# A change to a kernel

A Trainium2 kernel in Tile. Each change is traced through the code before it is run; then its result is given, and at the end why.

## The kernel

This version passes the check below. Parts that the changes do not touch are left out, as marked.

~~~python
from contextlib import ExitStack
import concourse.bass as bass
import concourse.tile as tile
from concourse import mybir
from concourse.bass import ds
from concourse.masks import make_identity
from concourse._compat import with_exitstack
F32 = mybir.dt.float32
I32 = mybir.dt.int32
BF16 = mybir.dt.bfloat16
F8 = mybir.dt.float8e4
AF = mybir.ActivationFunctionType
# ... lines 13 to 18 left out
P = 128
T = (N + P - 1) // P
NP = T * P
LAST = N - (T - 1) * P
D = 128
HID = 64
H = 8
HD = D // H
FF = 512
CH = (E + P - 1) // P
U = 17
GS = 3
NG = (U + GS - 1) // GS
WB, WF = 3, 3
VW = U + WB + WF
EW = VW * P
RC = (CH + P - 1) // P
CP = RC * P
# ... lines 37 to 43 left out
GT = 7
XB = 7
XW = D + H
HV = HD + 1
BIG = 1.0e30
FAR = 255.0
LN_EPS = 1e-5
SM_EPS = 1e-16
@with_exitstack
def gnn_kernel(ctx, tc, a, out):
    nc = tc.nc
    V, S, GP, PE, SY = nc.vector, nc.scalar, nc.gpsimd, nc.tensor, nc.sync
    PSUM = bass.MemoryType.PSUM
    dram = ctx.enter_context(tc.tile_pool(name="dram", bufs=1, space=bass.MemoryType.DRAM))
    const = ctx.enter_context(tc.tile_pool(name="const", bufs=1))
    psp = tc.tile_pool(name="ps", bufs=2, space=PSUM)
    ps_now = psp.__enter__(), {"mm": 2, "b": 2, "t": 2, "h": 2}
    src_e = dram.tile([EP, 1], F32, name="src_e")
    ew_e = dram.tile([EP, 1], F32, name="ew_e")
    dst_e = dram.tile([EP, 1], F32, name="dst_e")
# ... lines 64 to 69 stand in the diff
    last_d = dram.tile([T, 5, EW], BF16, name="last_d")
    ewf_d = dram.tile([3, CP * P], BF16, name="ewf_d")
    first_d = dram.tile([1, (CP + 16) * P], BF16, name="first_d")
    xd = dram.tile([NP, D], F32, name="xd")
    x2d = dram.tile([NP, 2 * D], F32, name="x2d")
    st_d = dram.tile([T, P, VW * P], F8, name="st_d")
    se_d = dram.tile([T, P, VW * P], F8, name="se_d")
    t1 = dram.tile([NP, HID + 2], F32, name="t1")
    t2 = dram.tile([NP, D + 2], F32, name="t2")
    tq = dram.tile([NP, 3 * D], BF16, name="tq")
    tkv = dram.tile([NP, D + XW], F32, name="tkv")
    ts_ = dram.tile([NP, D], F32, name="ts_")
    th = dram.tile([NP, D + 1], F32, name="th")
    ident = const.tile([P, P], F32, name="ident")
    make_identity(nc, ident)
    ones = const.tile([P, P], F32, name="ones")
# ... lines 86 to 89 left out
    GP.iota(jslot_i, pattern=[[1, K]], base=0, channel_multiplier=0)
# ... lines 91 to 93 left out
    GP.iota(nid_i, pattern=[[P, T]], base=0, channel_multiplier=1)
# ... lines 95 to 105 left out
    NOV = const.tile([1, 1], I32, name="NOV")
# ... lines 107 to 109 left out
    def psum(shape, tag, name):
        pool, banks = ps_now
        return pool.tile(shape, F32, tag=tag, name=name, bufs=banks[tag])
    def load(name, shape, src):
        w = const.tile(shape, F32, name="w_" + name)
        SY.dma_start(w, src)
        return w
    def mat(name):
        return load(name, list(a[name].shape), a[name])
# ... lines 119 to 122 left out
    def row(name):
        n = a[name].shape[0]
        return load(name, [P, n], a[name].partition_broadcast(P))
    w1x = const.tile([P, HID + 2], F32, name="w1x")
    w2x = const.tile([HID, D + 2], F32, name="w2x")
    avs = {}
    for wx, cols, n in ((w1x, HID, "1"), (w2x, D, "2")):
        S.dma_start(wx[:, :cols], a["L0_gnn_W" + n])
        avs[n] = const.tile([cols, 2], F32, name="av" + n)
        for i, c in enumerate(("src", "dst")):
            S.dma_start(avs[n][:, i:i + 1],
                        a[f"L0_gnn_a_{c}{n}"].rearrange("(p o) -> p o", o=1))
    work = ctx.enter_context(tc.tile_pool(name="work", bufs=2))
    epool = tc.tile_pool(name="edges", bufs=1)
    ep = epool.__enter__()
    rd_ = ep.tile([T, EW + 2], F32, name="raw_d")
    dd = ep.tile([P, RC * P + 1], F32, name="dd")
    sd = ep.tile([P, RC * P], F32, name="sd")
    ed_ = ep.tile([P, RC * P], F32, name="ed_")
    def rows_of(out, src, step, at, n):
        m = out.shape[1]
        lo = -(-max(0, -at) // step)
# ... lines 145 to 162 stand in the diff
    GP.iota(rd_i[0:1, :k], pattern=[[1, k]], base=-k, channel_multiplier=0)
    k = E - (U * P * (T - 1) - WB * P - 1)
    GP.iota(rd_i[96:, k:], pattern=[[1, EW + 2 - k]], base=4 * NP, channel_multiplier=0)
    GP.memset(dd_i[0:1, 0:1], -1)
    k = E - (P - 1) * RC * P
# ... lines 168 to 177 stand in the diff
        x = xp.tile([P, GT, D], F32, name="x_in", bufs=XB)
        n = min(GT, T - 1 - t0)
        SY.dma_start(x[:, :n, :],
                     a["x"][t0 * P:(t0 + n) * P, :].rearrange("(t p) c -> p t c", p=P))
        if n < GT:
            V.memset(x[:, n, :], 0.0)
            SY.dma_start(x[:LAST, n, :], a["x"][(T - 1) * P:N, :])
        return x
    def three(pool, x, shape, name):
        parts = []
        for i in range(3):
            b = pool.tile(shape, BF16, name=f"{name}b{i}")
            S.copy(b, x)
            parts.append(b)
            if i < 2:
                V.tensor_tensor(x, x, b, ALU.subtract)
        return parts
    def square(pool, x, shape, name):
# ... lines 196 to 198 left out
        hi = pool.tile(shape, BF16, name=name + "hi")
        S.copy(hi, i)
        yield
        lo = pool.tile(shape, BF16, name=name + "lo")
        V.tensor_tensor(lo, i, hi, ALU.subtract)
        yield
        return hi, lo
    blocks = dst_e[0:E, :].rearrange("(b w) o -> b (w o)", w=W)
    def lower(pool, first, target, n, name):
        j1 = pool.tile([n, NB], F32, name=name + "j1")
        nblk = pool.tile([n, 1], F32, name=name + "nb")
        V.tensor_scalar(j1, first[:n, :], target, None, op0=ALU.is_lt, op1=ALU.add,
                        accum_out=nblk)
        blk = pool.tile([n, 1], F32, name=name + "bk")
        V.tensor_scalar(blk, nblk, -1.0, 0.0, op0=ALU.add, op1=ALU.max)
# ... lines 214 to 216 left out
        GP.indirect_dma_start(out=db, out_offset=None, in_=blocks,
# ... lines 218 to 220 left out
        V.tensor_scalar(j2, db, target, None, op0=ALU.is_lt, op1=ALU.add, accum_out=within)
        r = pool.tile([n, 1], F32, name=name + "rw")
        V.scalar_tensor_tensor(r, blk, float(W), within, op0=ALU.mult, op1=ALU.add)
# ... lines 224 to 229 left out
    def chunks(out, x, on):
        o = out.rearrange("p (r b) -> p r b", b=RC)
        for b0 in range(0, RC, 4):
            n = min(4, RC - b0)
# ... lines 234 to 238 left out
    def small_rows(rp):
        ni_ = rp.tile([1, P], I32, name="ni_")
        GP.iota(ni_, pattern=[[1, P]], base=0, channel_multiplier=0)
# ... lines 242 to 245 left out
        hi, lo = yield from square(rp, n_, [1, P], "n2")
        o1 = rp.tile([1, P], BF16, name="o1")
        V.memset(o1, 1.0)
        for k, x in enumerate((hi, lo, m2, o1, o1)):
            SY.dma_start(nf_d[k:k + 1, :], x)
        SY.dma_start(NF, nf_d)
    def weight_rows(pool):
        n = RC * P // 4
# ... lines 254 to 277 left out
    def in_order(wp):
        V.tensor_copy(dd, dd_i)
        yield
        falls = wp.tile([P, RC * P], BF16, name="falls")
        nf = wp.tile([P, 1], F32, name="nf")
        V.scalar_tensor_tensor(falls, dd[:, 1:], 0.0, dd[:, :RC * P], op0=ALU.add, op1=ALU.is_lt,
                               accum_out=nf)
        yield
        V.tensor_copy(sd, sd_i)
# ... lines 287 to 289 left out
        V.tensor_copy(rd_, rd_i)
        V.tensor_scalar_min(unsorted, pf[:1, :1], 1.0)
        yield
        pad_i = wp.tile([1, EP - CP * P], I32, name="pad_i")
        GP.iota(pad_i, pattern=[[1, EP - CP * P]], base=5 * NP, channel_multiplier=0)
        pad = wp.tile([1, EP - CP * P], F32, name="pad")
        V.tensor_copy(pad, pad_i)
        zero = wp.tile([1, EP - CP * P], F32, name="zero")
        GP.memset(zero, 0.0)
        for d, x, y in ((dst_e, dd[:, 1:], pad), (src_e, sd, zero), (ew_e, ed_, zero)):
            SY.dma_start(flat(d), x)
            SY.dma_start(d[CP * P:EP, :].rearrange("(p f) o -> p (f o)", p=1), y)
            yield
    def from_lists():
        k = WB * P + 1
        SY.dma_start(rd_[0:1, k:], dst_e[0:EW + 2 - k, :].rearrange("(p f) o -> p (f o)", p=1))
        at1 = dst_e[U * P - k:U * P - k + 1, :]
        SY.dma_start(rd_[1:, :], bass.AP(at1.tensor, at1.offset, [[U * P, T - 1], [1, EW + 2]]))
        SY.dma_start(sd, flat(src_e))
        SY.dma_start(dd[0:1, 1:], dst_e[0:RC * P, :].rearrange("(p f) o -> p (f o)", p=1))
# ... lines 310 to 315 stand in the diff
        SY.dma_start(first_d[:, 0:P], zb[:, :P])
        SY.dma_start(first_d[:, (CP + 1) * P:], zb)
        none = wp.tile([1, T], I32, name="none")
        GP.memset(none, 0)
# ... lines 320 to 336 stand in the diff
        tid = wp.tile([T, 1], I32, name="tid")
        GP.iota(tid, pattern=[[0, 1]], base=0, channel_multiplier=1)
        tn = wp.tile([P, 1], F32, name="tn")
        V.tensor_copy(tn, tn_i)
        tn1 = wp.tile([P, 1], F32, name="tn1")
        V.tensor_scalar_mul(tn1, tn, -1.0)
        tn2 = wp.tile([P, 1], F32, name="tn2")
        V.tensor_scalar_add(tn2, tn, float(P))
        yield
        w = rd_[:, 1:EW + 1]
        eq = wp.tile([T, EW - P], BF16, name="eq")
        long_ = wp.tile([T, 1], F32, name="long_")
        V.scalar_tensor_tensor(eq, w[:, P:], 0.0, w[:, :EW - P], op0=ALU.add, op1=ALU.is_equal,
                               accum_out=long_)
        yield
        f = wp.tile([T, 2], F32, name="f")
# ... lines 353 to 360 left out
        flag = wp.tile([1, T], F32, name="flag")
        V.tensor_copy(flag, p2[:1, :T])
        zr = wp.tile([1, T], F32, name="zr")
        V.memset(zr, 0.0)
        ord_ = wp.tile([1, T], F32, name="ord_")
        V.tensor_tensor_scan(ord_, flag, zr, 0.0, op0=ALU.add, op1=ALU.add)
        V.tensor_copy(NOV, ord_[:, T - 1:T])
        at = wp.tile([1, T], F32, name="at")
        V.scalar_tensor_tensor(at, flag, -float(2 * T), ord_, op0=ALU.mult, op1=ALU.add)
# ... lines 370 to 377 left out
        at_i = wp.tile([T, 1], I32, name="at_i")
        V.tensor_copy(at_i, p3[:T, 0:1])
        GP.indirect_dma_start(out=list_d, in_=tid, in_offset=None,
# ... lines 381 to 384 left out
        yield from chunks(IDX, sd, V.tensor_copy)
        ch = wp.tile([P, RC * P], F32, name="ch")
        V.tensor_tensor(ch, dd[:, 1:], dd[:, :RC * P], ALU.not_equal)
        yield
        yield from chunks(FIRST, ch, S.copy)
        m = wp.tile([P, RC * P], BF16, name="m")
# ... lines 391 to 394 left out
        V.tensor_scalar(dl, w, tn1[:T, :], FAR, op0=ALU.add, op1=ALU.min)
        V.tensor_scalar_max(dl, dl, -1.0)
        yield
        xb = wp.tile([T, EW], BF16, name="xb")
        S.copy(xb, dl)
        SY.dma_start(feat_d[:, 2, :], xb)
        hi, lo = yield from square(wp, dl, [T, EW], "q")
        for k, y in ((3, hi), (4, lo)):
# ... lines 403 to 405 left out
    def before_gat1(dp, t0, x):
        at = slice(t0, t0 + GT)
        st = dp.tile([P, GT, V.BN_STATS_DIM], F32, name="st")
        for j in range(GT):
            V.bn_stats(st[:, j, :], x[:, j, :])
        yield
        mv = dp.tile([P, GT, V.BN_AGGR_DIM], F32, name="mv")
        for j in range(GT):
# ... lines 414 to 421 left out
        pm = psum([P, 512], "h", "pm")[:, :GT * (HID + 2)].rearrange("p (t c) -> p t c", t=GT)
        for j0, n in ((0, 4), (4, GT - 4)):
            h = dp.tile([P, 4, D], F32, name="h")
            for j in range(n):
                t = t0 + j0 + j
# ... lines 427 to 439 left out
        r = dp.tile([P, GT, HID + 2], F32, name="r")
        V.memset(r[:, :, HID:HID + 1], 1.0)
        S.copy(r[:, :, :HID], pm[:, :, :HID])
        V.tensor_copy(AM[:, at, :], pm[:, :, HID:])
        yield
        V.tensor_copy(r[:, :, HID + 1:], AM[:, at, 0:1])
        SY.dma_start(t1[t0 * P:(t0 + GT) * P, :].rearrange("(t p) c -> p t c", p=P), r)
# ... lines 447 to 451 left out
        V.scalar_tensor_tensor(MX, e0, 0.2, e0, op0=ALU.mult, op1=ALU.max)
# ... lines 453 to 456 left out
            V.tensor_copy(ADX[:, :, i, :], am)
            if i < 2:
                V.tensor_tensor(am, am, ADX[:, :, i, :], ALU.subtract)
    def run(gens, every, also):
        gens, live, more, turn = iter(gens), [], True, 0
        while more or live or also:
            if more and turn % every == 0:
                g = next(gens, None)
                more = g is not None
                if more:
                    live.append(g)
            live = [g for g in live if next(g, live) is not live]
            also = [g for g in also if next(g, also) is not also]
            turn += 1
    unsorted = const.tile([1, 1], I32, name="unsorted")
# ... lines 472 to 478 stand in the diff
        SY.dma_start(wqkv[:, i * D:(i + 1) * D], a["L1_gnn_W" + c])
        SY.dma_start(brow[:, i * D:(i + 1) * D], line(a["L1_gnn_b" + c]))
    b01, b02 = row("L0_gnn_b1"), row("L0_gnn_b2")
    wskip, wo = mat("L1_gnn_Wskip"), mat("L1_gnn_Wo")
    wf1 = mat("L1_gnn_Wf1")
    wf2 = load("wf2", [P, FF // P, D], a["L1_gnn_Wf2"].rearrange("(k p) c -> p k c", p=P))
    bskip = col("L1_gnn_bskip")
    bf1 = load("bf1", [P, FF // P], a["L1_gnn_bf1"].rearrange("(k p) -> p k", p=P))
    bo = load("bo", [1, D], line(a["L1_gnn_bo"]))
    SY.dma_start(brow[:, 4 * D:], line(a["L1_gnn_bf2"]))
    g1, bn1, g2, bn2 = col("L1_gnn_g1"), col("L1_gnn_b1"), row("L1_gnn_g2"), row("L1_gnn_b2")
    wres = const.tile([P, D], F32, name="wres")
    wd = load("wd", [P, D], a["L2_gnn_Wm"][0:D, :])
    ws = load("ws", [P, D], a["L2_gnn_Wm"][D:2 * D, :])
    bm = row("L2_gnn_bm")
# ... lines 494 to 499 left out
    with tc.tile_pool(name="prepared", bufs=1) as wp, tc.tile_pool(name="before", bufs=3) as dp:
        def fold(wx, rows_, cols, n):
# ... lines 502 to 504 left out
            wt = wp.tile([cols, rows_], F32, name="wt" + n)
# ... lines 506 to 512 left out
        def folds():
            for _ in range(40):
                yield
            yield from fold(w2x, HID, D, "2")
# ... lines 517 to 521 left out
            wt = wp.tile([P, D], F32, name="wst")
# ... lines 523 to 527 left out
            V.tensor_add(wres, pv, ident)
            pv = psum([P, P], "mm", "pv")
            PE.matmul(pv[:1, :], bskip, wo, start=True, stop=True)
            yield
            V.tensor_add(brow[:, 3 * D:4 * D], pv[:1, :], bo)
            yield
        for _ in fold(w1x, P, HID, "1"):
            pass
        def others():
            for _ in range(4):
                yield
            yield from in_order(wp)
            yield from prepared(wp)
        def tiles():
            for i in range(T // GT):
                if 2 <= i < T // GT - XB + 2:
# ... lines 544 to 551 stand in the diff
        with tc.tile_pool(name="prep", bufs=1) as pp:
            n_over = nc.values_load(NOV[0:1, 0:1], min_val=0, max_val=T)
            with tc.For_i(0, n_over) as i:
                t = nc.values_load(LIST[0:1, ds(i, 1)], min_val=0, max_val=T - 1)
                db = pp.tile([SP_, SF], F32, name="db")
                SY.dma_start(db, dst_e[0:E, :].rearrange("(p f) o -> p (f o)", p=SP_))
                fb = pp.tile([SP_, SF // W], F32, name="fb")
                V.tensor_copy(fb, db.rearrange("p (b w) -> p b w", w=W)[:, :, 0])
                SY.dma_start(firsts_d.rearrange("(p b) o -> p (b o)", p=SP_), fb)
                first = pp.tile([P, NB], F32, name="first")
                SY.dma_start(first, firsts_d.rearrange("b o -> (b o)").partition_broadcast(P))
                tg = pp.tile([P, 1], F32, name="tg")
                V.tensor_copy(tg, nid[:, ds(t, 1)])
                r0 = lower(pp, first, tg, P, "pa")
                tg1 = pp.tile([P, 1], F32, name="tg1")
                V.tensor_scalar_add(tg1, tg, 1.0)
# ... lines 568 to 570 left out
                V.tensor_copy(ROWG[:, ds(t, 1)], r0)
                V.tensor_copy(DEGG[:, ds(t, 1)], dg)
# ... lines 573 to 578 left out
                V.tensor_scalar(NCH[0:1, ds(i, 1)], mxi, K.bit_length() - 1, None,
                                op0=ALU.arith_shift_right)
    def w_(shape, name, bufs=None):
        return work.tile(shape, F32, name=name, bufs=bufs)
    def norm(src, rs, nm):
        st = w_([P, V.BN_STATS_DIM], "st")
        V.bn_stats(st, src)
# ... lines 586 to 595 left out
        S.activation(h, x, AF.Relu, bias=NM[:, t:t + 1], scale=RS[:, t:t + 1])
        return h
    def pre(t, x):
        yield from norm(x, RS[:, t:t + 1], NM[:, t:t + 1])
# ... lines 600 to 602 left out
    def features(src, t, c=D):
        x = w_([P, c], "x", 4)
        if src is not a["x"] or t < T - 1:
            SY.dma_start(x, src[rows(t), :])
        else:
            V.memset(x, 0.0)
            SY.dma_start(x[:LAST, :], src[t * P:N, :])
        return x
    def transposed(src, cols=D):
        pt = psum([P, 512], "mm", "pt")
        PE.transpose(pt[:cols, :P], src, ident)
        yield
        o = w_([P, P], "tp", bufs=4)
# ... lines 616 to 627 left out
    def rows(t):
        return slice(t * P, (t + 1) * P)
    def gat_begin(t, hT, wx, c, table):
# ... lines 631 to 637 left out
        SY.dma_start(table[rows(t), :], r[:, :c + 2])
# ... lines 639 to 650 left out
    def gat_end(r, c, bias):
# ... lines 652 to 655 left out
        V.scalar_tensor_tensor(o[:, :c], r[:, :c], z, bias, op0=ALU.mult, op1=ALU.add)
        return o[:, :c]
    def after_gat1(t, r, x):
        o = gat_end(r, HID, b01)
        S.activation(o, o, AF.Relu)
        yield
        oT = yield from transposed(o, HID)
        yield from gat_begin(t, oT, w2x, D, t2)
    def after_gat2(t, r, x):
# ... lines 665 to 668 left out
        SY.dma_start(x2d[rows(t), :], xx)
        yield
        hT = yield from transposed((yield from pre(t, xx[:, :D])))
# ... lines 672 to 678 left out
        r = w_([P, D + XW], "kv")
# ... lines 680 to 683 left out
        SY.dma_start(tkv[rows(t), :], r)
# ... lines 685 to 690 left out
        SY.dma_start(tq[rows(t), :], q3)
    def after_attn(t, r, x):
# ... lines 693 to 714 left out
        yield from norm(po, rs, nm)
        y = w_([P, D], "y")
        S.activation(y, po, AF.Identity, bias=nm, scale=rs)
# ... lines 718 to 739 left out
        yield from norm(p2, rs2, nm2)
        u = w_([P, D], "u")
        S.activation(u, p2, AF.Identity, bias=nm2, scale=rs2)
# ... lines 743 to 745 left out
        SY.dma_start(xd[rows(t), :], u)
        hT = yield from transposed((yield from pre(t, u)))
# ... lines 748 to 752 left out
        SY.dma_start(ts_[rows(t), :], r)
    def after_max(t, r, x):
        yield
        hT = yield from transposed(act_norm(t, x))
# ... lines 757 to 762 left out
        has = w_([P, 1], "has")
# ... lines 764 to 766 left out
        gT = yield from transposed(g)
# ... lines 768 to 780 left out
        SY.dma_start(xd[rows(t), :], x)
        yield
        yield from norm(x, RS[:, t:t + 1], NM[:, t:t + 1])
# ... lines 784 to 786 left out
        SY.dma_start(th[rows(t), :], h3)
    def after_sum(t, r, x):
# ... lines 789 to 793 left out
        V.scalar_tensor_tensor(o, r[:, :D], z, x, op0=ALU.mult, op1=ALU.add)
# ... lines 795 to 799 left out
    def listed(table, c, begin, chunk, wid, ew=False, dt=F32):
        with tc.tile_pool(name="loop", bufs=1) as lp, tc.tile_pool(name="edge", bufs=1) as ed:
            acc = lp.tile([P, XW], F32, name="l_acc")
# ... lines 803 to 811 left out
            res = lp.tile([P, XW], F32, name="l_res")
            st = {"acc": acc, "m": m, "s": s, "ad": adt, "q": qt, "q3": q3, "h": hr, "deg": deg, "ed": ed,
                  "res": res}
            n_over = nc.values_load(NOV[0:1, 0:1], min_val=0, max_val=T)
            with tc.For_i(0, n_over) as i:
                t = nc.values_load(LIST[0:1, ds(i, 1)], min_val=0, max_val=T - 1)
                n = nc.values_load(NCH[0:1, ds(i, 1)], min_val=0, max_val=E // K + 1)
                end = begin(t, st)
                V.tensor_copy(at, ROWG[:, ds(t, 1)])
                V.tensor_copy(deg, DEGG[:, ds(t, 1)])
                V.tensor_copy(rem, deg)
                with tc.For_i(0, n):
                    pos = lp.tile([P, K], F32, name="l_pos")
                    V.tensor_scalar(pos, jslot, at, float(E - 1), op0=ALU.add, op1=ALU.min)
                    pos_i = lp.tile([P, K], I32, name="l_pos_i")
                    V.tensor_copy(pos_i, pos)
                    def fetch(src, name):
                        f = lp.tile([P, K], F32, name=name)
                        for j in range(K):
                            GP.indirect_dma_start(
                                out=f[:, j:j + 1], out_offset=None, in_=src,
                                in_offset=bass.IndirectOffsetOnAxis(ap=pos_i[:, j:j + 1], axis=0))
                        return f
                    idf = fetch(src_e, "l_idf")
                    idx = lp.tile([P, K], I32, name="l_idx")
                    V.tensor_copy(idx, idf)
                    if ew:
                        st["ew"] = fetch(ew_e, "l_ew")
                    g = ed.tile([P, K, c], dt, name="l_g")
                    for j in range(K):
                        GP.indirect_dma_start(
                            out=g[:, j, :], out_offset=None, in_=table,
                            in_offset=bass.IndirectOffsetOnAxis(ap=idx[:, j:j + 1], axis=0))
                    mk = ed.tile([P, K], F32, name="mk")
                    V.tensor_scalar(mk, jslot, rem, None, op0=ALU.is_lt)
                    ng = ed.tile([P, K], F32, name="ng")
                    V.tensor_scalar(ng, mk, BIG, -BIG, op0=ALU.mult, op1=ALU.add)
                    chunk(g, mk, ng, st)
# ... lines 850 to 856 stand in the diff
            SY.dma_start(h[:, :c + 2], table[ds(t * P, P), :])
            V.tensor_copy(ad, AD[:, ds(t, 1)])
            V.tensor_copy(acc[:, :c], h[:, :c])
            V.memset(s[:, 0:1], 1.0)
            V.tensor_copy(m[:, 0:1], MX[:, ds(t, 1)])
            def end():
                V.tensor_copy(res[:, :c], acc[:, :c])
                V.tensor_copy(res[:, c:c + 1], s[:, 0:1])
            return end
        def chunk(g, mk, ng, st):
            m, s, acc, ad, ed = (st["m"][:, 0:1], st["s"][:, 0:1], st["acc"][:, :c], st["ad"],
                                 st["ed"])
            e = ed.tile([P, K], F32, name="e")
            V.tensor_scalar(e, g[:, :, c + 1], ad, None, op0=ALU.add)
            V.scalar_tensor_tensor(e, e, 0.2, e, op0=ALU.mult, op1=ALU.max)
            V.tensor_add(e, e, ng)
# ... lines 873 to 884 left out
            V.scalar_tensor_tensor(s, s, corr, cs, op0=ALU.mult, op1=ALU.add)
# ... lines 886 to 889 left out
            V.scalar_tensor_tensor(acc, acc, corr, red[:, :c], op0=ALU.mult, op1=ALU.add)
        listed(table, c + 2, begin, chunk, c + 1)
    def attn_listed():
        def begin(t, st):
            SY.dma_start(st["q3"], tq[ds(t * P, P), :])
# ... lines 895 to 897 left out
            def end():
                V.tensor_copy(st["res"], st["acc"])
            return end
        def chunk(g, mk, ng, st):
# ... lines 902 to 920 left out
            red = ed.tile([P, XW], F32, name="redh")
# ... lines 922 to 925 left out
        listed(tkv, D + XW, begin, chunk, XW)
    def plain_listed(table, c, init, ew, chunk):
        def begin(t, st):
            V.memset(st["acc"], init)
            def end():
                V.tensor_copy(st["res"][:, :D], st["acc"][:, :D])
                V.tensor_copy(st["res"][:, D:D + 1], st["deg"])
# ... lines 933 to 936 left out
    def max_chunk(g, mk, ng, st):
        acc, ew, ed = st["acc"][:, :D], st["ew"], st["ed"]
        for j in range(K):
            V.scalar_tensor_tensor(g[:, j, :], st["ww"], ew[:, j:j + 1], g[:, j, :],
                                   op0=ALU.mult, op1=ALU.add)
# ... lines 942 to 958 left out
    def one_hot(out, pm):
        S.activation(out, pm[:, :out.shape[1], :], AF.Relu, scale=-1.0, bias=ones[:, 0:1],
# ... lines 961 to 971 left out
    RG = 4
    RU = RG * NG
    def last_rows(pool):
        tn_i = pool.tile([T, 1], I32, name="tn_i", bufs=1)
        V.tensor_scalar(tn_i, nid_i[:T, 0:1], -P, None, op0=ALU.mult)
        tn1 = pool.tile([T, 1], F32, name="tn1", bufs=1)
# ... lines 978 to 980 left out
        o1 = pool.tile([T, n], BF16, name="lo1", bufs=1)
        V.memset(o1, 1.0)
        for c0 in range(0, EW, n):
            n = min(n, EW - c0)
            rd_ = pool.tile([T, 4 * P + 1], F32, name="lrd")
            k = max(0, WB * P - c0)
            if k:
                V.memset(rd_[0:1, :k], -1.0)
            if k < n + 1:
                e0 = c0 + k - WB * P
                SY.dma_start(rd_[0:1, k:n + 1],
                             dst_e[e0:e0 + n + 1 - k, :].rearrange("(p f) o -> p (f o)", p=1))
            at1 = dst_e[(U - WB) * P + c0:(U - WB) * P + c0 + 1, :]
# ... lines 994 to 997 left out
            lst = pool.tile([T, 4 * P], F32, name="lst")[:, :n]
            V.tensor_tensor(lst, rd_[:, 1:n + 1], rd_[:, :n], ALU.not_equal)
            yield
            dl = pool.tile([T, 4 * P], F32, name="ldl")[:, :n]
            V.tensor_scalar(dl, rd_[:, :n], tn1, FAR, op0=ALU.add, op1=ALU.min)
            yield
            V.tensor_scalar(dl, dl, -1.0, -FAR, op0=ALU.max, op1=ALU.add)
            yield
            V.tensor_tensor(dl, dl, lst, ALU.mult)
            yield
            V.tensor_scalar_add(dl, dl, FAR)
            yield
            xb = pool.tile([T, 4 * P], BF16, name="lxb")[:, :n]
            S.copy(xb, dl)
            hi, lo = yield from square(pool, dl, [T, n], f"lq{n}")
# ... lines 1013 to 1018 stand in the diff
        tail, e2_last = (0, 0, 0), None
        banks = {}
        source, width = None, D
        made, whole = True, True
        def __init__(self):
            self.rhs, self.gs, self.f, self.fa, self.x, self.n0 = {}, {}, {}, {}, {}, {}
            self.st, self.se, self.acc = {}, {}, {}
        def load(self, u):
            yield
        def load2(self, u):
            yield
        def x_load(self, t):
            if self.source is not None:
                self.x[t] = features(self.source, t, self.width)
            yield
        def gather(self, u, i):
            c, n = groups_of(u)[i]
            g = self.pool.tile([P, GS, self.wid], self.dt, name="g", bufs=self.bufs)
            for j in range(n):
                k = u * U + c + j
                GP.indirect_dma_start(
# ... lines 1040 to 1057 left out
        def batches(self, t):
            ws = [w for w in range(VW) if 0 <= t * U + w - WB < CH]
            return [ws[i:i + 4] for i in range(0, len(ws), 4)]
        def batch(self, t, b, n):
# ... lines 1062 to 1066 left out
            if self.whole:
                se = self.pool.tile([P, 4, P], F32, name="sef", bufs=3)[:, :len(ws), :]
# ... lines 1069 to 1074 left out
            yield
            if not self.whole:
                se = self.se[t][:, at, :]
            if self.made:
                S.copy(se, self.se[t][:, at, :])
            else:
                one_hot(se, pm)
            if not self.whole and b == n - 1:
                SY.dma_start(se_d[t], self.se[t].rearrange("p w n -> p (w n)"))
            yield
            for j, w in enumerate(ws):
                x, i = self.rhs[t * U + w - WB]
                m = x.shape[2]
                PE.matmul(acc[:, :m], se[:, j, :], x[:, i, :], start=(b == 0 and j == 0),
                          stop=(b == n - 1 and j == len(ws) - 1))
            yield
# ... lines 1091 to 1097 stand in the diff
            yield from post(t, r, self.x.pop(t, None))
        def listed_too(self, t, r):
            w = self.wids
            V.copy_predicated(r[:, :w], FLAG[:, t:t + 1].to_broadcast([P, w]), self.gt[:, :w])
        def summed(self, acc, w):
            r = self.pool.tile([P, XW], F32, name="r")
            if self.whole:
                S.copy(r[:, :w], acc[:, :w])
                yield
            else:
                r3 = self.pool.tile([P, 2, XW], F32, name="r3")
                S.copy(r3[:, :, :w], acc[:, w:3 * w].rearrange("p (i c) -> p i c", i=2))
                yield
                V.tensor_add(r[:, :w], acc[:, :w], r3[:, 0, :w])
                V.tensor_add(r[:, :w], r[:, :w], r3[:, 1, :w])
            return r
    def edge_pass(name, table, wid, dt, wids, work_of, post, extra=()):
        nonlocal ps_now
        w = work_of
        with tc.tile_pool(name=name, bufs=2) as pool, \
                tc.tile_pool(name="ps_" + name, bufs=1, space=PSUM) as pp, tc.manual_schedule():
            ps_now, w.pool, w.table, w.wid, w.dt, w.wids = (pp, w.banks), pool, table, wid, dt, wids
            cal = {}
            def at(r, rank, g):
                cal.setdefault(r, []).append((rank, g))
            for u in range(T):
                r0 = u * RU
                at(r0 - RU, 0, w.load(u))
                at(r0 + RU - 4 - w.tail[0] * (u == T - 1), 0, w.load2(u))
                for i, _ in enumerate(groups_of(u)):
                    at(r0 - RU + i * RG, 0, w.gather(u, i))
                    at(r0 + i * RG, 5, w.e1(u, i))
                    if w.e2_at is not None:
                        e2_at = w.e2_at if u < T - 2 else w.e2_last or w.e2_at
                        at(r0 + e2_at[i] - w.tail[0] * (u == T - 1), 4, w.e2(u, i))
                if w.chain_at is not None:
                    at(r0 + w.chain_at - w.tail[0] * (u == T - 1), 3, w.chain(u))
                n = len(w.batches(u))
                rt = r0 + w.tile_at
                loads = rt - RU
                rt -= w.tail[1] * (u == T - 2) + w.tail[2] * (u == T - 1)
                at(min(loads, rt + RU - 9 - 3 * (n - 1) - 2), 0, w.tile_load(u))
                at(rt, 0, w.x_load(u))
                for b in range(n):
                    at(rt + RU - 9 - 3 * (n - 1 - b), 2, w.batch(u, b, n))
                at(rt + RU - 4, 1, w.ends(u, post))
            for g in extra:
                at(0, 1, g(pool))
            live, r = [], min(cal)
            while live or cal:
                live += cal.pop(r, [])
                live.sort(key=lambda g: g[0])
                live = [g for g in live if next(g[1], live) is not live]
                r += 1
    def nodes_of(pool, u):
        f = pool.tile([5, EW], BF16, name="fe", bufs=2)
        SY.dma_start(f[:, :U * P], feat_d[u, :, WB * P:(WB + U) * P])
        if u > 0:
            SY.dma_start(f[:, U * P:(U + WF) * P], feat_d[u - 1, :, (WB + U) * P:])
        if u + 1 < T:
            SY.dma_start(f[:, (U + WF) * P:], feat_d[u + 1, :, :WB * P])
        return f
    def spread(u, f, sts, c, n, each):
        todo = [(u, c, c, n)]
        if u > 0 and c < WF:
            todo.append((u - 1, c, U + c, min(n, WF - c)))
        lo = max(c, U - WB)
        if u + 1 < T and lo < c + n:
            todo.append((u + 1, lo, U + WF + lo - (U - WB), c + n - lo))
        pm = {}
        lag = 0 if f is None else 2
        for i in range(len(todo) + lag):
# ... lines 1170 to 1174 left out
            if lag and 1 <= i <= len(todo):
                _, _, at, m = todo[i - 1]
# ... lines 1177 to 1188 left out
    def logits(pool, k, h, u):
        g = -(-U // k)
        lg = pool.tile([P, k, g + 2, h], F32, name="lg", bufs=4)
# ... lines 1192 to 1206 left out
    def node_max(pool, lg, n0, k, h, pb):
# ... lines 1208 to 1211 left out
        def forward():
            s0, n, lt = todo
            V.tensor_tensor_scan(fw[:, s0 * P:(s0 + n) * P], n0[:, s0 * P:(s0 + n) * P],
                                 lt[:r, :n, :].rearrange("p j e -> p (j e)"),
                                 fw[:, s0 * P - 1:s0 * P] if s0 else 0.0,
                                 op0=ALU.add, op1=ALU.max)
# ... lines 1218 to 1231 left out
        V.tensor_tensor_scan(bw[:, ::-1], n0[:, P + 1:w + 1][:, ::-1], fw[:, P:][:, ::-1], 0.0,
                             op0=ALU.add, op1=ALU.max)
# ... lines 1234 to 1247 left out
    class gat(Pass):
        chain_at, e2_at, tile_at = RU + 5, range(RU + 13, 2 * RU + 1, 2), 2 * RU
        def __init__(self, c, source=None):
# ... lines 1251 to 1256 left out
            self.lg, self.am, self.p, self.lo, self.hs = {}, {}, {}, {}, {}
# ... lines 1258 to 1267 left out
        def e1(self, u, i):
# ... lines 1269 to 1283 left out
            yield from spread(u, self.f[u], self.st[u], c0, n, each)
            S.copy(lg[:, 0, 1 + c0:1 + c0 + n, :], self.gs[u, i][:, :n, c + 1:c + 2])
            if c0 + n - 1 == last:
                if not self.made:
                    SY.dma_start(st_d[u], self.st[u].rearrange("p w n -> p (w n)"))
                am = self.am[u] = pool.tile([P, U, 2], F32, name="am", bufs=3)
                n = last + 1
                V.tensor_reduce(am[:, :n, :],
                                ex[:, :6 * n].rearrange("p (c s v) -> p c v s", s=3, v=2),
                                AX.X, ALU.add)
            yield
        def chain(self, u):
# ... lines 1296 to 1301 left out
            pb = yield from node_max(pool, lg, self.n0[u], 1, 1, ps_)
            ml = pool.tile([P, 2, U], F32, name="ml")
            V.tensor_tensor(ml[:, 0, :n], am[:, :n, 0], pb[:, 0, :n, 0], ALU.add)
            V.tensor_tensor(ml[:, 1, :n], am[:, :n, 0], lg[:, 0, 1:1 + n, 0], ALU.add)
# ... lines 1306 to 1314 left out
            lo = self.lo[u] = pool.tile([P, U, 2], F32, name="lo")
            fi = FIRST[:, u * U:u * U + n]
            V.tensor_mul(lo[:, :n, 0], p[:, 1, :n], fi)
            S.copy(lo[:, :n, 1], fi)
            yield
        def e2(self, u, i):
            pool, c, w = self.pool, self.c, self.w
            c0, m = groups_of(u)[i]
            if self.whole:
                xs = pool.tile([P, GS, w], F32, name="xf", bufs=14)
# ... lines 1325 to 1329 left out
            if self.whole:
                S.copy(x[:, :, c + 1:], self.lo[u][:, c0:c0 + m, :])
            else:
                yield
                S.copy(x[:, :, c + 1:], self.lo[u][:, c0:c0 + m, :])
                xs = pool.tile([P, GS, 3 * w], BF16, name="xs", bufs=12)
                yield from split_in_place(xs[:, :m, :], x, w)
# ... lines 1337 to 1339 left out
        def tile_load(self, t):
            yield from super().tile_load(t)
            hs = self.hs[t] = self.pool.tile([P, self.c + 2], F32, name="hs_", bufs=3)
            SY.dma_start(hs, self.table[rows(t), :])
            yield
        def result(self, t, acc):
            pool, c, w = self.pool, self.c, self.w
            r = yield from self.summed(acc, w)
# ... lines 1348 to 1350 left out
            V.scalar_tensor_tensor(r[:, :c + 1], self.hs[t][:, :c + 1], corr, r[:, :c + 1],
                                   op0=ALU.mult, op1=ALU.add)
            self.listed_too(t, r)
            return r
    class attn(Pass):
        bufs, source, width = 17, x2d, 2 * D
        chain_at, tile_at = RU + 7, 2 * RU + 2
        e2_at = [RU + 15 + r for r in (0, 2, 4, 6, 7, 11)]
        tail, e2_last = (11, 12, 29), range(RU + 15, RU + 21)
# ... lines 1360 to 1363 left out
        def load(self, u):
            self.st[u] = self.node_hots(u)
            for t in (u, u + 1):
                if t < T and t not in self.q:
                    self.q[t] = self.pool.tile([P, 3 * D], BF16, name="q", bufs=5)
                    SY.dma_start(self.q[t], tq[rows(t), :])
# ... lines 1370 to 1373 left out
        def e1(self, u, i):
# ... lines 1375 to 1380 left out
            def each(k, t, st, first, stop):
                if first:
                    qe.append(by4("qe", "qe"))
# ... lines 1384 to 1386 left out
            yield from spread(u, None, self.st[u], c0, n, each)
# ... lines 1388 to 1391 left out
        def chain(self, u):
# ... lines 1393 to 1397 left out
            pb = yield from node_max(pool, lg, self.n0[u], 3, H, ps_)
# ... lines 1399 to 1404 left out
        def e2(self, u, i):
# ... lines 1406 to 1409 left out
            xs = pool.tile([P, GS, XW], F32, name="xf", bufs=14)
# ... lines 1411 to 1414 left out
        def result(self, t, acc):
            r = yield from self.summed(acc, XW)
            self.listed_too(t, r)
            return r
    class maximum(Pass):
        feats, bufs, source, made = last_d, 20, xd, False
# ... lines 1421 to 1425 left out
        def load(self, u):
            pool = self.pool
            e0, n = u * U * P, chunks_of(u) * P
            w = self.w[u] = pool.tile([9, U * P], BF16, name="w", bufs=3)
            for i in range(3):
                SY.dma_start(w[3 * i:3 * i + 3, :n], ewf_d[:, e0:e0 + n])
            n0 = self.n0[u] = pool.tile([P, U * P], BF16, name="n0", bufs=3)
            SY.dma_start(n0[:, :n], first_d[0, P + e0:P + e0 + n].partition_broadcast(P))
            yield
        def e1(self, u, i):
# ... lines 1436 to 1445 left out
            fm = pool.tile([P, GS, P], F32, name="fm", bufs=4)
            V.tensor_tensor_scan(fm[:, :m, :].rearrange("p j e -> p (j e)"), self.n0[u][:, cols],
                                 pg, self.prev, op0=ALU.add, op1=ALU.max)
# ... lines 1449 to 1454 left out
            ft = pool.tile([P, GS, D + 1], F32, name="xf", bufs=12)
# ... lines 1456 to 1460 left out
        def result(self, t, acc):
            r = yield from self.summed(acc, D + 1)
            self.listed_too(t, r)
            return r
    class total(maximum):
        bufs, made = 24, True
# ... lines 1467 to 1473 left out
                self.rhs[u * U + c0 + j] = self.gs[u, i], j
            yield
    some_r = nc.values_load(some[0:1, 0:1], min_val=0, max_val=T + 1)
    with tc.If(some_r > 0):
        unsorted_r = nc.values_load(unsorted[0:1, 0:1], min_val=0, max_val=1)
        with tc.If(unsorted_r > 0):
            sort_edges(tc, a, dram, psum, ident, None, src_e, ew_e, dst_e)
            from_lists()
            with tc.tile_pool(name="again", bufs=1) as wp:
                none = wp.tile([1, T], I32, name="none_")
                V.memset(none, 0)
                SY.dma_start(list_d.rearrange("(p t) c -> p (t c)", p=1), none)
                for _ in prepared(wp):
                    pass
        places()
# ... lines 1489 to 1495 stand in the diff
    edge_pass("attn", tkv, D + XW, F32, XW, attn(), after_attn)
    with tc.tile_pool(name="wwp", bufs=1) as wp:
        ww = wp.tile([P, D], F32, name="ww")
        SY.dma_start(ww, a["L2_gnn_Wm"][2 * D, :].partition_broadcast(P))
        def with_ww(g, mk, ng, st):
            st["ww"] = ww
            max_chunk(g, mk, ng, st)
        plain_listed(ts_, D, -BIG, True, with_ww)
    edge_pass("max", ts_, D, F32, D + 1, maximum(), after_max)
    plain_listed(th, D + 1, 0.0, False, sum_chunk)
    edge_pass("sum", th, D + 1, F32, D + 1, total(), after_sum)
def sort_edges(tc, a, dram, psum, ident, tri, src_e, ew_e, dst_e):
    nc = tc.nc
    V, S, G, PE, SY = nc.vector, nc.scalar, nc.gpsimd, nc.tensor, nc.sync
    B = SP_
    cnt_d = dram.tile([NP, 1], F32, name="cnt_d")
    start_d = dram.tile([NP, 1], F32, name="start_d")
    rank_d = dram.tile([E, 1], F32, name="rank_d")
    def at(ix):
        return bass.IndirectOffsetOnAxis(ap=ix[:, 0:1], axis=0)
    def col(ap, e, n):
        return ap[ds(e, n)].rearrange("(p o) -> p o", o=1)
    with tc.tile_pool(name="sort", bufs=1) as sp:
# ... lines 1519 to 1525 left out
        with tc.For_i(0, E, B) as e:
            dc = sp.tile([B, 1], I32, name="dc")
            SY.dma_start(dc, col(a["dst"], e, B))
            dr = sp.tile([B, B], I32, name="dr")
            SY.dma_start(dr, a["dst"][ds(e, B)].partition_broadcast(B))
# ... lines 1531 to 1542 left out
            V.scalar_tensor_tensor(last, rk, 1.0, tot, op0=ALU.add, op1=ALU.is_lt)
            V.scalar_tensor_tensor(last, last, float(NP), dcf, op0=ALU.mult, op1=ALU.add)
# ... lines 1545 to 1548 left out
            SY.dma_start(rank_d[ds(e, B), :], rk)
            G.indirect_dma_start(out=cnt_d, out_offset=at(to), in_=tot, in_offset=None,
                                 bounds_check=NP - 1, oob_is_err=False)
# ... lines 1552 to 1554 left out
        V.tensor_tensor_scan(run, cnt, zero, 0.0, op0=ALU.add, op1=ALU.add)
# ... lines 1556 to 1562 left out
        V.tensor_tensor_scan(runs, tots, zrow, 0.0, op0=ALU.add, op1=ALU.add)
# ... lines 1564 to 1569 left out
        V.tensor_scalar(run, run, base, None, op0=ALU.add)
        SY.dma_start(start_d.rearrange("(p t) o -> p (t o)", p=P), run)
        with tc.For_i(0, E, B) as e:
            dc = sp.tile([B, 1], I32, name="dc2")
            SY.dma_start(dc, col(a["dst"], e, B))
            sc = sp.tile([B, 1], I32, name="sc2")
            SY.dma_start(sc, col(a["src"], e, B))
            wc = sp.tile([B, 1], F32, name="wc2")
            SY.dma_start(wc, col(a["edge_weight"], e, B))
            rk = sp.tile([B, 1], F32, name="rk2")
            SY.dma_start(rk, rank_d[ds(e, B), :])
# ... lines 1581 to 1588 left out
            for dst, val in ((dst_e, dcf), (src_e, scf), (ew_e, wc)):
                G.indirect_dma_start(out=dst, out_offset=at(to), in_=val, in_offset=None,
                                     bounds_check=E - 1, oob_is_err=False)
_INS = [
    "x", "src", "dst", "edge_weight",
# ... lines 1594 to 1600 left out
def kernel(**inputs):
    import numpy as np
    import concourse.bacc as bacc
    from concourse.bass_utils import run_bass_kernel_spmd
    nc = bacc.Bacc("TRN2", target_bir_lowering=False, num_devices=1)
    arrays, aps = {}, {}
    for name in _INS:
        v = np.ascontiguousarray(inputs[name])
        arrays[f"in_{name}"] = v
        aps[name] = nc.dram_tensor(f"in_{name}", v.shape, mybir.dt.from_np(v.dtype),
# ... lines 1611 to 1616 left out
~~~

## The check

Each version is built for the chip and then run in the instruction-level simulator with its race detector on. The run must end, and the outputs must be finite and agree with the reference within bounds. A version can fail by a data race, a semaphore race, a deadlock, NaN or inf, wrong values, a read of memory that it has not written, or a refusal by the build. The simulator fills memory that was never written with NaN and refuses most reads of bytes that still belong to an earlier tile. Tile gives a tile its slot at its first write; tiles of one tag take their slots in the order in which the code first writes them, while other ready work may be reordered; a deadlock over slots is found when the kernel is built. The race detector takes semaphore waits and drains, with what follows from them, as order. Queue order serves between TensorE's matmuls and transposes, except in the row-tile case below; on another engine it does not order a compute instruction's write after an earlier compute instruction's read, whatever the distance. It also counts as data races, when nothing orders them, two engines on one PSUM bank and 32-partition quadrant, reads included; two matmuls from different row tiles of one tiling mode into one bank and quadrant; and two Pool instructions in which different Q7 cores both read or both write the same 16 partitions, the cores being counted from each operand's start partition. A wait on an engine's compute instruction covers its earlier compute instructions. Most reads of SBUF or PSUM bytes last written under another tensor's name are refused, padding included.

## Change 1, to the kernel above

~~~diff
--- before.py
+++ after.py
@@ -64,6 +64,7 @@
     firsts_d = dram.tile([NB, 1], F32, name="firsts_d")
     list_d = dram.tile([T, 1], I32, name="list_d")
     gen_d = dram.tile([NP, XW], F32, name="gen_d")
+    gen1_d = dram.tile([NP, HID + 1], F32, name="gen1_d")
     nf_d = dram.tile([5, P], BF16, name="nf_d")
     ww_d = dram.tile([3, D], BF16, name="ww_d")
     feat_d = dram.tile([T, 5, EW], BF16, name="feat_d")
@@ -145,18 +146,18 @@
         hi = (E - at - m) // step + 1
         if lo > 0:
             k = -at
-            S.dma_start(out[0:1, k:], src[0:m - k].rearrange("(p f) -> p f", p=1))
+            SY.dma_start(out[0:1, k:], src[0:m - k].rearrange("(p f) -> p f", p=1))
         while lo < min(hi, n):
             k = min(hi, n) - lo
             k = k // 16 * 16 or k
             first = src[at + lo * step:at + lo * step + 1]
-            S.dma_start(out[lo:lo + k, :],
+            SY.dma_start(out[lo:lo + k, :],
                         bass.AP(first.tensor, first.offset, [[step, k], [1, m]]))
             lo += k
         for p in range(lo, n):
             k = E - at - p * step
             if k > 0:
-                S.dma_start(out[p:p + 1, :k],
+                SY.dma_start(out[p:p + 1, :k],
                             src[E - k:E].rearrange("(p f) -> p f", p=1))
     rd_i, dd_i, sd_i = (t.bitcast(I32) for t in (rd_, dd, sd))
     k = WB * P + 1
@@ -168,10 +169,6 @@
     GP.iota(dd_i[96:, k + 1:], pattern=[[1, RC * P - k]], base=4 * NP, channel_multiplier=0)
     GP.memset(sd_i[96:, k:], 0)
     GP.memset(ed_[96:, k:], 0.0)
-    rows_of(dd_i, a["dst"], RC * P, -1, P)
-    rows_of(sd_i, a["src"], RC * P, 0, P)
-    rows_of(rd_i, a["dst"], U * P, -WB * P - 1, T)
-    rows_of(ed_, a["edge_weight"], RC * P, 0, P)
     xpool = tc.tile_pool(name="xin", bufs=1)
     xp = xpool.__enter__()
     def x_in(t0):
@@ -310,6 +307,14 @@
         before = dst_e[RC * P - 1:RC * P, :]
         SY.dma_start(dd[1:, :], bass.AP(before.tensor, before.offset,
                                         [[RC * P, P - 1], [1, RC * P + 1]]))
+    def zeroed(d, z, n):
+        c = d.shape[1]
+        dz = d.rearrange("(p t) c -> p (t c)", p=P)
+        for k in range(T // n):
+            SY.dma_start(dz[:, k * n * c:(k + 1) * n * c], z)
+            yield
+    def gen_of(wid):
+        return gen1_d if wid == HID + 1 else gen_d
     def fixed(wp):
         zb = wp.tile([1, 15 * P], BF16, name="zb")
         GP.memset(zb, 0.0)
@@ -320,17 +325,15 @@
         SY.dma_start(list_d.rearrange("(p t) c -> p (t c)", p=1), none)
         o1 = wp.tile([T, EW], BF16, name="o1")
         GP.memset(o1, 1.0)
-        z = wp.tile([P, 7 * XW], F32, name="zeros")
+        z = wp.tile([P, 14 * (HID + 1)], F32, name="zeros")
         GP.memset(z, 0.0)
         yield
         for k in (0, 1):
             SY.dma_start(feat_d[:, k, :], o1)
             yield
-        gz = gen_d.rearrange("(p t) c -> p (t c)", p=P)
-        for k in range(T // 7):
-            SY.dma_start(gz[:, k * 7 * XW:(k + 1) * 7 * XW], z)
-            if k % 2:
-                yield
+        for _ in range(48):
+            yield
+        yield from zeroed(gen1_d, z, 14)
     def prepared(wp):
         tn_i = wp.tile([P, 1], I32, name="tn_i")
         GP.iota(tn_i, pattern=[[0, 1]], base=0, channel_multiplier=P)
@@ -472,7 +475,15 @@
     some = const.tile([1, 1], I32, name="some")
     order = tc.manual_schedule()
     order.__enter__()
-    xs_in = [x_in(t0) for t0 in range(0, XB * GT, GT)]
+    xs_in = [x_in(0)]
+    rows_of(dd_i, a["dst"], RC * P, -1, P)
+    xs_in.append(x_in(GT))
+    rows_of(rd_i, a["dst"], U * P, -WB * P - 1, T)
+    xs_in.append(x_in(2 * GT))
+    rows_of(sd_i, a["src"], RC * P, 0, P)
+    xs_in.append(x_in(3 * GT))
+    rows_of(ed_, a["edge_weight"], RC * P, 0, P)
+    xs_in += [x_in(t0) for t0 in range(4 * GT, XB * GT, GT)]
     wqkv = const.tile([P, 3 * D], F32, name="wqkv")
     brow = const.tile([1, 5 * D], F32, name="brow")
     for i, c in enumerate("qkv"):
@@ -544,8 +555,8 @@
                     xs_in.append(x_in((i - 2 + XB) * GT))
                 yield before_gat1(dp, i * GT, xs_in[i])
         run(tiles(), 5, [others(), fixed(wp), small_rows(wp), folds()])
+        V.tensor_tensor(some, NOV, unsorted, ALU.add)
         logits_of_loops(dp)
-        V.tensor_tensor(some, NOV, unsorted, ALU.add)
     xpool.__exit__(None, None, None)
     order.__exit__(None, None, None)
     def places():
@@ -850,7 +861,7 @@
                     V.tensor_scalar_add(at, at, float(K))
                     V.tensor_scalar_add(rem, rem, -float(K))
                 end()
-                SY.dma_start(gen_d[ds(t * P, P), :wid], res[:, :wid])
+                SY.dma_start(gen_of(wid)[ds(t * P, P), :wid], res[:, :wid])
     def gat_listed(table, c):
         def begin(t, st):
             h, m, s, acc, ad, res = (st[k] for k in ("h", "m", "s", "acc", "ad", "res"))
@@ -1013,6 +1024,12 @@
             for k, y in enumerate((o1[:, :n], o1[:, :n], xb, hi, lo)):
                 SY.dma_start(last_d[:, k, c0:c0 + n], y)
             yield
+    def zero_rows(pool):
+        z = pool.tile([P, 7 * XW], F32, name="zeros", bufs=1)
+        V.memset(z, 0.0)
+        for _ in zeroed(gen_d, z, 7):
+            for _ in range(2 * RU):
+                yield
     class Pass:
         feats, bufs = feat_d, 18
         chain_at, e2_at, tile_at = None, None, None
@@ -1091,7 +1108,7 @@
         def ends(self, t, post):
             acc = self.acc.pop(t)
             gt = self.pool.tile([P, XW], F32, name="gt")
-            SY.dma_start(gt[:, :self.wids], gen_d[rows(t), :self.wids])
+            SY.dma_start(gt[:, :self.wids], gen_of(self.wids)[rows(t), :self.wids])
             self.gt = gt
             r = yield from self.result(t, acc)
             yield
@@ -1489,7 +1506,7 @@
         gat_listed(t1, HID)
     epool.__exit__(None, None, None)
     psp.__exit__(None, None, None)
-    edge_pass("gat1", t1, HID + 2, F32, HID + 1, gat(HID), after_gat1, [last_rows, weight_rows])
+    edge_pass("gat1", t1, HID + 2, F32, HID + 1, gat(HID), after_gat1, [last_rows, weight_rows, zero_rows])
     gat_listed(t2, D)
     edge_pass("gat2", t2, D + 2, F32, D + 1, gat(D, a["x"]), after_gat2)
     attn_listed()
~~~

### Trace

1. The hunks in order.
- New DRAM tile `gen1_d`, [NP, HID+1] = [NP, 65] F32.
- `rows_of` issues its three DMAs from `SY` instead of `S`.
- The four `rows_of` calls leave their place before `xpool`.
- New helpers `zeroed(d, z, n)` and `gen_of(wid)`.
- `fixed`: tile "zeros" shrinks from 7·136 = 952 to 14·65 = 910 columns. After 48 idle turns it zeroes `gen1_d` and no longer `gen_d`.
- The `rows_of` calls reappear inside `tc.manual_schedule()`, between the first `x_in` loads.
- `V.tensor_tensor(some, NOV, unsorted, ALU.add)` moves ahead of `logits_of_loops(dp)`.
- `listed` stores to `gen_of(wid)`.
- New generator `zero_rows`: tile "zeros" [P, 952], bufs=1, in the gat1 pool, zeroes `gen_d`.
- `ends` loads from `gen_of(self.wids)`.
- `zero_rows` joins the extras of the gat1 pass.

2. The value of T. `before_gat1` runs `T // GT` times with GT = 7 and writes `t1` in blocks of seven tiles, and the old zeroing looped `T // 7`, so 7 divides T. `rd_` is [T, EW+2], so T ≤ 128. The line `GP.iota(rd_i[96:, k:], ... base=4 * NP ...)` pads the tail whose start `k` is computed for row T−1, so row T−1 lies at or beyond partition 96 and T ≥ 97. The multiples of 7 in that range are 98, 105, 112, 119 and 126. The line defining N is left out.

3. Narrowing T. A Pool operand starting at partition 96 with U = 17 chunks per tile gives about T·17·128 edge slots. `dd` is [P, RC·P+1] with RC = ceil(CH/128). The edges must nearly fill T·17 chunks, since `k = E - (U * P * (T - 1) - WB * P - 1)` has to lie between 0 and EW+2 = 2946. This holds for any of the five values given a suitable E, so it fixes nothing.

4. Does `zeroed(gen1_d, z, 14)` cover all rows? `dz` is [128, T·65]. Trip k writes columns k·910 to (k+1)·910, matching the 910 columns of `z`. For T = 98: trip 0 covers 0–909, trip 3 covers 2730–3639, trip 6 covers 5460–6369, and 98·65 = 6370, so the tensor is full. T = 112 and 126 also divide by 14. T = 105 or 119 would leave seven rows per partition as NaN, later loaded into `gt`. The printed lines do not show that case: three of five values cover fully, and `96:` as the pad start lies closest to 98. This stays a residual risk, not a finding.

5. `zeroed(gen_d, z, 7)`. Here c = XW = 136, and each slice is 952 columns wide, equal to `z` in `zero_rows`. It makes T // 7 trips, the same ranges as the removed loop, so `gen_d` is covered whole.

6. Which callers reach which tensor? `gat_listed(t1, HID)` calls `listed(..., c + 1)` with wid = 65, and `edge_pass("gat1", ..., HID + 1, ...)` sets wids = 65: both choose `gen1_d`. gat2 uses 129 on both sides, attn 136, max and sum pass `D + 1` = 129 to `edge_pass`. The wid passed inside `plain_listed` is left out; its `res` holds D+1 columns. Writer and reader agree in every printed pass, and `[:, :65]` is the full width of `gen1_d`.

7. Who writes `gen1_d` before its first read? `run` loops `while more or live or also`, so `fixed(wp)` is exhausted, the 48 idle turns and all zero DMAs included, before `run` returns. The overflow stores in `listed` are traced later, under `tc.If(some_r > 0)`, and the loads in `ends` later still. `gen1_d` is a tile of the `dram` pool, so its write-after-write and read-after-write dependencies get semaphores from Tile. The Trainium skill's DMA page ("DMA: Bandwidth & Descriptors") warns that a shared queue does not order two DMAs; the order here comes from the tracked dependency on the tile, not from `SY`. The release of `z` in `wp` depends on those DMA reads as well.

8. Does the late zeroing of `gen_d` erase or miss data? In gat1 neither `listed` nor `ends` touches `gen_d` any longer, since wid = 65 routes away. RU = RG·NG = 4·6 = 24, so one zero DMA is issued every 48 turns. For T = 98: DMA 0 at turn 0, DMA 6 at turn 288, DMA 13 at turn 624, generator done near turn 672, against a pass of about 98·24 = 2352 turns. Even a longer generator would finish, as the loop is `while live or cal`. The first later access is `gat_listed(t2, D)`, traced after `edge_pass("gat1", ...)` returns. Zero, overflow store, load: that order holds for gat2, attn, max and sum.

9. The new `V.memset(z, 0.0)`. It is an F32 SBUF write on VectorE with no input, which is legal. It runs at turn 0 beside `last_rows` and `weight_rows`, and touches only its own tile. One tile is drawn under the tag with bufs=1, written once and read 14 times, so no later tile waits for the slot and no slot cycle forms. The first DMA waits for the memset on `SY`; the memset waits on nothing in the pass.

10. Space. The gat1 pool grows by 952·4 = 3808 bytes per partition; the tile "zeros" in `wp` shrinks by 168 bytes. The total of the gat1 pool cannot be formed, because many tile shapes are left out. gat1 gathers at 66 columns (18·3·66·4 = 14256 bytes) where attn gathers at 264 columns (17·3·264·4 = 53856 bytes), which suggests room, though gat1 also carries the extras' tiles.

11. The moved `rows_of` calls. The Pool fills come first in trace order: `rd_i[96:, k:]`, `dd_i[96:, k + 1:]`, `sd_i[96:, k:]` and `ed_[96:, k:]` are partly overwritten by the DMAs. The calls move later, so fill still precedes load. The first readers are `V.tensor_copy(dd, dd_i)`, `V.tensor_copy(sd, sd_i)` and `V.tensor_copy(rd_, rd_i)` and, for `ed_`, the store `SY.dma_start(flat(d), x)`, all in `in_order`, reached through `run`, after the four calls. Source and destination dtypes match (I32 views for `dst` and `src`, F32 for weights), so no cast is asked of the hardware-descriptor queue, and SP and ACT are both of that kind. Can `SY` block in a cycle? For its data a `rows_of` DMA waits only on Pool iotas and memsets traced earlier. `x_in` still draws XB = 7 tiles for 7 slots: 0, 7, 14, 21, then 28, 35, 42. No cycle arises.

12. The moved `some`. `NOV` is written by `V.tensor_copy(NOV, ord_[:, T - 1:T])` in `prepared` and `unsorted` by `V.tensor_scalar_min(unsorted, ...)` in `in_order`. Both sit in `others()`, which `run` drains before the add. The printed lines of `logits_of_loops` write `MX` and `ADX`, not these scalars.

13. Weighing. No printed line yields a fault on any schedule. Two risks remain, both tied to omitted lines: the 3808 extra bytes in the gat1 pool, which would be refused at build, and a T not divisible by 14, which would leave part of `gen1_d` unwritten. The riskiest new access is the load `gen_of(self.wids)[rows(t), :self.wids]` in gat1, closed by `yield from zeroed(gen1_d, z, 14)` finishing inside `run`. The version is expected to pass.

Verdict before the run: it passes the check (chance of passing: 85 in 100).

### Result

The version passed the check. It also gave the right result on a Trainium2 chip.

## Why change 1 passed

A near version produced NaN or inf:

~~~text
NonfiniteError: gen_d_68 has 8320 nan elements, 100%
~~~

From that version to this one:

~~~diff
--- before.py
+++ after.py
@@ -65,4 +65,5 @@
     list_d = dram.tile([T, 1], I32, name="list_d")
     gen_d = dram.tile([NP, XW], F32, name="gen_d")
+    gen1_d = dram.tile([NP, HID + 1], F32, name="gen1_d")
     nf_d = dram.tile([5, P], BF16, name="nf_d")
     ww_d = dram.tile([3, D], BF16, name="ww_d")
@@ -307,4 +308,12 @@
         SY.dma_start(dd[1:, :], bass.AP(before.tensor, before.offset,
                                         [[RC * P, P - 1], [1, RC * P + 1]]))
+    def zeroed(d, z, n):
+        c = d.shape[1]
+        dz = d.rearrange("(p t) c -> p (t c)", p=P)
+        for k in range(T // n):
+            SY.dma_start(dz[:, k * n * c:(k + 1) * n * c], z)
+            yield
+    def gen_of(wid):
+        return gen1_d if wid == HID + 1 else gen_d
     def fixed(wp):
         zb = wp.tile([1, 15 * P], BF16, name="zb")
@@ -317,8 +326,13 @@
         o1 = wp.tile([T, EW], BF16, name="o1")
         GP.memset(o1, 1.0)
+        z = wp.tile([P, 14 * (HID + 1)], F32, name="zeros")
+        GP.memset(z, 0.0)
         yield
         for k in (0, 1):
             SY.dma_start(feat_d[:, k, :], o1)
             yield
+        for _ in range(48):
+            yield
+        yield from zeroed(gen1_d, z, 14)
     def prepared(wp):
         tn_i = wp.tile([P, 1], I32, name="tn_i")
@@ -848,5 +862,5 @@
                     V.tensor_scalar_add(rem, rem, -float(K))
                 end()
-                SY.dma_start(gen_d[ds(t * P, P), :wid], res[:, :wid])
+                SY.dma_start(gen_of(wid)[ds(t * P, P), :wid], res[:, :wid])
     def gat_listed(table, c):
         def begin(t, st):
@@ -1011,4 +1025,10 @@
                 SY.dma_start(last_d[:, k, c0:c0 + n], y)
             yield
+    def zero_rows(pool):
+        z = pool.tile([P, 7 * XW], F32, name="zeros", bufs=1)
+        V.memset(z, 0.0)
+        for _ in zeroed(gen_d, z, 7):
+            for _ in range(2 * RU):
+                yield
     class Pass:
         feats, bufs = feat_d, 18
@@ -1089,5 +1109,5 @@
             acc = self.acc.pop(t)
             gt = self.pool.tile([P, XW], F32, name="gt")
-            SY.dma_start(gt[:, :self.wids], gen_d[rows(t), :self.wids])
+            SY.dma_start(gt[:, :self.wids], gen_of(self.wids)[rows(t), :self.wids])
             self.gt = gt
             r = yield from self.result(t, acc)
@@ -1487,5 +1507,5 @@
     epool.__exit__(None, None, None)
     psp.__exit__(None, None, None)
-    edge_pass("gat1", t1, HID + 2, F32, HID + 1, gat(HID), after_gat1, [last_rows, weight_rows])
+    edge_pass("gat1", t1, HID + 2, F32, HID + 1, gat(HID), after_gat1, [last_rows, weight_rows, zero_rows])
     gat_listed(t2, D)
     edge_pass("gat2", t2, D + 2, F32, D + 1, gat(D, a["x"]), after_gat2)
~~~

The exposed place is the load in `Pass.ends`. For every tile it copies `[rows(t), :self.wids]` of the overflow table into `gt`, listed or not, while `listed` stores rows only for the `n_over` tiles in `LIST`. The rule, from the check and the message: unwritten memory holds NaN, and here the load itself reports it, although `copy_predicated` would take only flagged rows. Every row must be written before its first load.

The near version has `SY.dma_start(gt[:, :self.wids], gen_d[rows(t), :self.wids])` and, in the lines shown, no zeroing of `gen_d`. The count fits gat1: 128 · (HID + 1) = 128 · 65 = 8320, all NaN, likely the load of its first unlisted tile. In the kernel before the change the `gz` loop in `fixed` protected this line.

This version routes width 65 through `gen_of` to `gen1_d`, for both store and load. `yield from zeroed(gen1_d, z, 14)` is drained by `run` before either. `zero_rows` zeroes `gen_d` during gat1, where nothing else touches it, and `while live or cal` finishes it before `gat_listed(t2, D)`. Tile's dependencies on the DRAM tiles order these DMAs. The NaN stop is likely the simulator's alone; the near version on a chip is not run.

The trace in hindsight. The forecast was right. Steps 7 and 8 decided it: `gen1_d` is zeroed inside `run`, and `gen_d` is zeroed before `gat_listed(t2, D)`. Steps 2 to 4 rested on the left-out N and on a guess of T = 98; step 6 on the left-out width in `plain_listed`; step 10 on left-out shapes; step 12 on the left-out lines of `logits_of_loops`. The pass settles both open doubts: the 3808 extra bytes fit in the gat1 pool, and the zeroing in blocks of 14 covered every row loaded, so T is 98, 112 or 126. The trace named no second fault.

To carry over. When the zeroing of a DRAM scratch table is moved, delayed or split by width, find every unconditional load of that table and check that a write under the same tensor name covers those rows and columns earlier in trace order, even where a predicate later discards the data.
